# A change to a kernel

A Trainium2 kernel in raw Bass. Each change is traced through the code before it is run; then its result is given, and at the end why.

## The inputs

From the reference program:

~~~python
kernel_name = 'mk_lm_tower_d1_tok_ids1024_r4_34e422'
~~~

The reference program's inputs, by name, type and shape:

~~~text
x: int32 [16, 128]
L0_tok_level_emb: float32 [32, 256]
L0_attn_Wq: float32 [256, 256]
L0_attn_bq: float32 [256]
L0_attn_Wk: float32 [256, 64]
L0_attn_bk: float32 [64]
L0_attn_Wv: float32 [256, 64]
L0_attn_bv: float32 [64]
L0_attn_Wo: float32 [256, 256]
L0_attn_bo: float32 [256]
L0_ffn_W1: float32 [1024, 256]
L0_ffn_b1: float32 [1024]
L0_ffn_W2: float32 [256, 1024]
L0_ffn_b2: float32 [256]
~~~

## The kernel

This version passes the check below. Parts that the changes do not touch are left out, as marked.

~~~python
from contextlib import ExitStack
import concourse.bass as bass
from concourse import mybir
F32 = mybir.dt.float32
F32R = mybir.dt.float32r
BF16 = mybir.dt.bfloat16
I32 = mybir.dt.int32
ALU = mybir.AluOpType
ACT = mybir.ActivationFunctionType
AX_X = mybir.AxisListType.X
P = 128
OPEN_TOKENS = (40, 91, 123)
CLOSE_TOKENS = (41, 93, 125)
EMB_SCALE = 0.15
EPS = 1e-5
ABSENT = -1e30
def level_tower(nc, x, emb, Wq, bq, Wk, bk, Wv, bv, Wo, bo, W1, b1, W2, b2, out):
    B, S = x.shape
    L, D = emb.shape
    KVD = Wk.shape[1]
    HD = 16
    KV = KVD // HD
    G = D // HD // KV
    F = W1.shape[0]
    KC = D // P
    FC = F // P
    BG = P // L
    NG = B // BG
    HALF = NG // 2
    H2 = G // 2
    GB = BG * KV
    RH = HALF * P
    VW = KVD + KV
    SCALE = float(HD) ** -0.5
    assert S == P and L == 32 and D == 2 * P and G == 4 and KV == 4 and NG == 4 and F % P == 0
    ctx = ExitStack()
    with ctx:
        def sb(name, shape, dt=F32):
            return ctx.enter_context(nc.sbuf_tensor(name, shape, dt))
        def sem(name):
            return ctx.enter_context(nc.semaphore(name))
        pswt = [ctx.enter_context(nc.psum_tensor(f"pswt{i}", [P, 512], F32)) for i in range(2)]
        psmisc = [ctx.enter_context(nc.psum_tensor(f"psmisc{i}", [P, 512], F32)) for i in range(2)]
        psg = [ctx.enter_context(nc.psum_tensor(f"psg{i}", [P, 512], F32)) for i in range(NG)]
# ... lines 45 to 59 left out
        b1c = sb("b1c", [P, FC])
        w1 = sb("w1", [P, FC, D])
        w2 = sb("w2", [P, KC, F])
        identf = sb("identf", [P, P])
# ... lines 64 to 84 left out
        oh = sb("oh", [P, NG, S], F32R)
# ... lines 86 to 111 left out
        hb = sb("hb", [P, NG, D])
        st2 = sb("st2", [P, NG, 6])
        mv2 = sb("mv2", [P, NG, 2])
        ve2 = sb("ve2", [P, NG])
        rs2 = sb("rs2", [P, NG])
        xn2 = sb("xn2", [P, NG, D])
        xhi = sb("xhi", [P, KC, NG, P], F32R)
        xlo = sb("xlo", [P, KC, NG, P], F32R)
        asum = sb("asum", [P, 4])
        thr = sb("thr", [P, 2])
        aw = sb("aw", [P, 2, 2048])
        sg = sb("sg", [P, 2, 2048], BF16)
        tern = sb("tern", [P, 2, 2048], BF16)
        w1T = sb("w1T", [P, FC, KC, P], F32R)
        w2T = sb("w2T", [P, FC, D], F32R)
        NHB = 3
        hr = sb("hr", [P, NHB, RH])
        hh = sb("hh", [P, NHB, RH], F32R)
        hl = sb("hl", [P, NHB, RH], F32R)
        fin = sb("fin", [P, NG, D])
        fhi = sb("fhi", [P, NG, D], F32R)
        flo = sb("flo", [P, NG, D], F32R)
        osb = sb("osb", [P, NG, BG, D])
        d_tok, d_emb, d_wq, d_wk, d_wv, d_bq, d_bk, d_bv = (sem("d_" + n) for n in "tok emb wq wk wv bq bk bv".split())
        d_bo, d_b1, d_b2 = (sem("d_" + n) for n in "bo b1 b2".split())
        d_w1 = [sem(f"d_w1_{i}") for i in range(2)]
        d_w2 = [sem(f"d_w2_{i}") for i in range(2)]
        d_wo = [sem(f"d_wo_{i}") for i in range(4)]
        d_out = sem("d_out")
        c_ones = sem("c_ones")
        c_iota = sem("c_iota")
        c_misc = sem("c_misc")
        c_pnum = sem("c_pnum")
        c_ident = sem("c_ident")
        c_sel = sem("c_sel")
# ... lines 147 to 188 left out
        a_ms = sem("a_ms")
# ... lines 190 to 200 left out
        g_hb = sem("g_hb")
# ... lines 202 to 204 left out
        g_rs2 = sem("g_rs2")
        v_xn2 = sem("v_xn2")
        p_xT2 = sem("p_xT2")
        a_xhi = sem("a_xhi")
        v_xlo = sem("v_xlo")
        a_abs = sem("a_abs")
        a_sgn = sem("a_sgn")
        g_sgn = sem("g_sgn")
        p_gam = [sem(f"p_gam{i}") for i in range(2)]
        v_thr = sem("v_thr")
        v_tern = sem("v_tern")
        p_wt = sem("p_wt")
        a_wt = sem("a_wt")
        p_f1 = sem("p_f1")
        a_hr = sem("a_hr")
        v_hh = sem("v_hh")
        v_hl = sem("v_hl")
        p_f2 = sem("p_f2")
        p_acc = sem("p_acc")
        v_fin = sem("v_fin")
        v_fhi = sem("v_fhi")
        v_flo = sem("v_flo")
        p_out = sem("p_out")
        a_out = sem("a_out")
        v_out = sem("v_out")
        block = ctx.enter_context(nc.Block())
        w1_rows = W1.rearrange("(p j) d -> p j d", j=FC)
        w2_rows = W2.rearrange("(c p) f -> p c f", p=P)
        wo_rows = Wo.rearrange("(k a e d) n -> a e k d n", k=KV, a=2, e=H2)
        def halves(w, i):
            return w1[:, i * FC // 2:(i + 1) * FC // 2, :].rearrange("p j d -> p (j d)") if w == 0 else w2[:, i, :]
        @block.sync
        def _(sp):
            sp.dma_start(tok[:], x).then_inc(d_tok, 16)
            sp.dma_start(wk1[:], Wk.rearrange("(c p) n -> p c n", p=P)).then_inc(d_wk, 16)
            sp.dma_start(wq[:], Wq.rearrange("(c p) n -> p c n", p=P)).then_inc(d_wq, 16)
            sp.dma_start(bk1[:], bk.unsqueeze(0)).then_inc(d_bk, 16)
            sp.dma_start(brow[:], bq.unsqueeze(0)).then_inc(d_bq, 16)
            sp.dma_start(wv[:], Wv.rearrange("(c p) n -> p c n", p=P)).then_inc(d_wv, 16)
            sp.dma_start(bvr[:], bv.unsqueeze(0)).then_inc(d_bv, 16)
            for i in range(2):
                c = slice(i * FC // 2, (i + 1) * FC // 2)
                sp.dma_start(w1[:, c, :], w1_rows[:, c, :]).then_inc(d_w1[i], 16)
            for i in range(2):
                sp.dma_start(w2[:, i, :], w2_rows[:, i, :]).then_inc(d_w2[i], 16)
            for a in range(2):
                for e in range(H2):
                    sp.dma_start(wo[64 * a:64 * a + 64, e, :], wo_rows[a, e]).then_inc(d_wo[2 * a + e], 16)
            sp.dma_start(bo_bc[:], bo.unsqueeze(0).to_broadcast([P, D])).then_inc(d_bo, 16)
            sp.dma_start(b1c[:], b1.rearrange("(p j) -> p j", j=FC)).then_inc(d_b1, 16)
            sp.dma_start(b2_bc[:], b2.unsqueeze(0).to_broadcast([P, D])).then_inc(d_b2, 16)
            out_t = out.rearrange("b s d -> s b d")
            for g in range(NG):
                for e in range(2):
                    if e == 0:
                        sp.wait_ge(a_out, g + 1)
                    else:
                        sp.wait_ge(v_out, g + 1)
                    b0 = g * BG + 2 * e
                    sp.dma_start(out_t[:, b0:b0 + 2, :], osb[:, g, 2 * e:2 * e + 2, :]).then_inc(d_out, 16)
            sp.wait_ge(d_out, 16 * 2 * NG)
        @block.gpsimd
        def _(pool):
            nc.gpsimd.memset(sc0[:], 0.0).then_inc(c_scan, 1)
            nc.gpsimd.memset(sc1[:], 0.0).then_inc(c_scan, 1)
            pool.wait_ge(c_scan, 2)
            nc.gpsimd.memset(sc1[:].rearrange("b (s e) -> b s e", e=2)[:, :, 0:1], float(1 - L)).then_inc(c_scan, 1)
            nc.gpsimd.iota(pidx[:], pattern=[[0, 1]], base=0, channel_multiplier=1).then_inc(c_iota, 1)
            nc.gpsimd.iota(ridx[:], pattern=[[-1, P]], base=P, channel_multiplier=1).then_inc(c_iota, 1)
            nc.gpsimd.iota(jdx[:], pattern=[[1, GB]], base=0, channel_multiplier=0).then_inc(c_iota, 1)
            nc.gpsimd.memset(mhalf[:], -0.5).then_inc(c_misc, 1)
            nc.gpsimd.memset(ones[:], 1.0).then_inc(c_ones, 1)
            pool.wait_ge(v_ve1, 1)
            pool.wait_ge(c_misc, 1)
            nc.gpsimd.tensor_tensor(rs1[:], ve1[:], mhalf[:], ALU.pow).then_inc(g_rs1, 1)
            nc.gpsimd.memset(mxr[:].bitcast(F32), 0.0).then_inc(c_misc, 1)
            pool.wait_ge(v_vo, 2)
            pool.wait_ge(v_cpos, 2)
            for g in range(NG):
                bs = slice(g * BG, (g + 1) * BG)
                nc.gpsimd.tensor_tensor(voc[:, bs, :], vo[:].unsqueeze(1).to_broadcast([P, BG, VW]),
                                        cpos[:, bs].unsqueeze(2).to_broadcast([P, BG, VW]), ALU.mult).then_inc(g_voc, 1)
            for i in range(2):
                pool.wait_ge(d_w2[i], 16)
                nc.gpsimd.tensor_scalar(sg[:, 1, i * 1024:(i + 1) * 1024], halves(1, i), 0.0, 0.5,
                                        ALU.is_ge, ALU.subtract).then_inc(g_sgn, 1)
            pool.wait_ge(d_b2, 16)
            for h in range(NG // HALF):
                gs = range(h * HALF, (h + 1) * HALF)
                c = slice(h * HALF, (h + 1) * HALF)
                pool.wait_ge(v_ve2, (h + 1) * HALF)
                nc.gpsimd.tensor_tensor(rs2[:, c], ve2[:, c], mhalf[:].to_broadcast([P, HALF]), ALU.pow).then_inc(g_rs2, 1)
                for g in gs:
                    nc.gpsimd.tensor_tensor(hb[:, g, :], hq[:, g, :], b2_bc[:], ALU.add).then_inc(g_hb, 1)
        @block.scalar
        def _(act):
            act.dma_start(emb4[:], emb.unsqueeze(0).to_broadcast([BG, L, D])).then_inc(d_emb, 16)
            act.wait_ge(v_warm, 2)
            nc.scalar.activation(tiny[0:1, 1:2], tiny[0:1, 0:1], ACT.Exp).then_inc(a_table, 1)
            act.wait_ge(d_wk, 16)
            nc.scalar.activation(wk[:], wk1[:].unsqueeze(2).to_broadcast([P, KC, 2, KVD]), ACT.Copy).then_inc(a_wk, 1)
            act.wait_ge(d_bk, 16)
            nc.scalar.activation(bkr[:], bk1[:].unsqueeze(1).to_broadcast([1, 2, KVD]), ACT.Copy).then_inc(a_bkr, 1)
            act.wait_ge(d_wq, 16)
            for k in range(KC):
                nc.scalar.activation(wqh[:, k].rearrange("p h (k d) -> p h k d", k=KV),
                                     wq[:, k, :].rearrange("p (k h d) -> p h k d", k=KV, h=G), ACT.Copy).then_inc(a_wqh, 1)
            act.wait_ge(d_bq, 16)
            nc.scalar.activation(bqr[:].rearrange("p h (k d) -> p h k d", k=KV), brow[:].rearrange("p (k h d) -> p h k d", k=KV, h=G),
                                 ACT.Copy).then_inc(a_bqr, 1)
            act.wait_ge(p_xT1, 1)
            nc.scalar.activation(xT1[:], psmisc[0][:, 0:KC * P].rearrange("p (k n) -> p k n", k=KC), ACT.Copy).then_inc(a_xT1, 1)
            def magnitudes(w, i):
                act.wait_ge((d_w1, d_w2)[w][i], 16)
                nc.scalar.activation(aw[:, w, i * 1024:(i + 1) * 1024], halves(w, i), ACT.Abs,
                                     accum_out=asum[:, 2 * w + i:2 * w + i + 1]).then_inc(a_abs, 1)
            def signs(i):
                nc.scalar.activation(sg[:, 0, i * 1024:(i + 1) * 1024], halves(0, i), ACT.Sign).then_inc(a_sgn, 1)
            def weights_out(u):
                act.wait_ge(p_wt, u + 1)
                src = (pswt, psg)[u // 4][u % 2][:, :]
                j = 2 * (u % 4)
                if u < 4:
                    nc.scalar.activation(w1T[:, j:j + 2, :, :].rearrange("p j k f -> p (j k f)"), src, ACT.Copy).then_inc(a_wt, 1)
                else:
                    nc.scalar.activation(w2T[:, j:j + 2, :].rearrange("p j d -> p (j d)"), src, ACT.Copy).then_inc(a_wt, 1)
            def max_out(g):
                act.wait_ge(p_mt, g + 1)
                nc.scalar.activation(ms[:, g, :], psmisc[g % 2][0:64, 0:P], ACT.Copy).then_inc(a_ms, 1)
            def exps(g):
                act.wait_ge(p_et, g + 1)
                if g == 0:
                    act.wait_ge(v_cpos, 2)
                for b in range(BG):
                    n = g * BG + b
                    nc.scalar.activation(et[:, g, b, :], psg[g][:, b * P:(b + 1) * P], ACT.Exp,
                                         bias=cabs[:, n:n + 1]).then_inc(a_exp, 1)
            def ctx_out(g):
                act.wait_ge(p_cT, g + 1)
                src = psg[g][0:64, :].rearrange("p (b a e l) -> p a b e l", b=BG, a=2, e=H2)
                for a in range(2):
                    dst = cT[64 * a:64 * a + 64, g].rearrange("p e b l -> p b e l")
                    nc.scalar.activation(dst, src[:, a], ACT.Copy).then_inc(a_cT, 1)
            def x_hi(g):
                act.wait_ge(p_xT2, g + 1)
                nc.scalar.activation(xhi[:, :, g, :], psg[g][:, 0:KC * P].rearrange("p (k n) -> p k n", k=KC),
                                     ACT.Copy).then_inc(a_xhi, 1)
            def hidden(h, j):
                n = h * FC + j
                act.wait_ge(p_f1, n + 1)
                if n == 0:
                    act.wait_ge(d_b1, 16)
                if n >= NHB:
                    act.wait_ge(v_hl, n - NHB + 1)
                nc.scalar.activation(hr[:, n % NHB, :], pswt[n % 2][:, 0:RH], ACT.Relu, bias=b1c[:, j:j + 1]).then_inc(a_hr, 1)
            def result(g):
                for b in range(2):
                    act.wait_ge(p_out, g * BG + b + 1)
                    ins = nc.scalar.activation(osb[:, g, b, :], psg[b][:, 0:D], ACT.Copy)
                ins.then_inc(a_out, 1)
            magnitudes(0, 0)
            magnitudes(0, 1)
            signs(0)
            magnitudes(1, 0)
            max_out(0)
            signs(1)
            max_out(1)
            exps(0)
            max_out(2)
            exps(1)
            max_out(3)
            exps(2)
            magnitudes(1, 1)
            ctx_out(0)
            ctx_out(1)
            exps(3)
            weights_out(0)
            ctx_out(2)
            weights_out(1)
            ctx_out(3)
            weights_out(2)
            x_hi(0)
            x_hi(1)
            weights_out(3)
            hidden(0, 0)
            hidden(0, 1)
            for u in range(4, 8):
                weights_out(u)
            hidden(0, 2)
            x_hi(2)
            hidden(0, 3)
            x_hi(3)
            for j in range(4, FC):
                hidden(0, j)
            for j in range(4):
                hidden(1, j)
            result(0)
            hidden(1, 4)
            hidden(1, 5)
            result(1)
            hidden(1, 6)
            hidden(1, 7)
            result(2)
            result(3)
        @block.vector
        def _(dve):
            V = nc.vector
            V.memset(warm[:], 0.0).then_inc(v_warm, 1)
            V.memset(tiny[:], 0.0).then_inc(v_warm, 1)
            dve.wait_ge(c_iota, 1)
            V.tensor_scalar(pint[:, 0:1], pidx[:], L - 1, None, ALU.bitwise_and).then_inc(c_mod, 1)
            V.tensor_scalar(pint[:, 1:2], pidx[:], 4, KV - 1, ALU.logical_shift_right, ALU.bitwise_and).then_inc(c_mod, 1)
            V.tensor_scalar(pint[:, 2:3], pidx[:], 5, None, ALU.logical_shift_right).then_inc(c_mod, 1)
            dve.wait_ge(c_iota, 2)
            V.tensor_scalar(identf[:], ridx[:], float(P), None, ALU.is_equal).then_inc(c_ident, 1)
            dve.wait_ge(c_mod, 3)
            V.tensor_copy(pnum[:], pint[:]).then_inc(c_pnum, 1)
            dve.wait_ge(c_pnum, 1)
# ... lines 423 to 428 left out
            for i, t in enumerate(CLOSE_TOKENS):
                dve.wait_ge(v_cmp, i + 1)
                V.scalar_tensor_tensor(cmp[:, 3 + i, :], tok[:], float(t), cmp[:, i, :], ALU.is_equal, ALU.subtract).then_inc(v_pair, 1)
            dve.wait_ge(v_pair, 2)
            V.tensor_tensor(cmp[:, 6, :], cmp[:, 3, :], cmp[:, 4, :], ALU.add).then_inc(v_sum, 1)
            dve.wait_ge(d_emb, 16)
            V.bn_stats(st1[:], emb4[:]).then_inc(v_st1, 1)
            dve.wait_ge(v_pair, 3)
            dve.wait_ge(v_sum, 1)
            dve.wait_ge(c_scan, 3)
            V.tensor_tensor(sc0[:].rearrange("b (s e) -> b s e", e=2)[:, :, 0], cmp[:, 6, :], cmp[:, 5, :], ALU.add).then_inc(v_sum, 1)
            dve.wait_ge(v_st1, 1)
            V.bn_aggr(mv1[:], st1[:]).then_inc(v_mv1, 1)
            dve.wait_ge(v_mv1, 1)
            V.tensor_scalar(ve1[:], mv1[:, 1:2], EPS / EMB_SCALE ** 2, None, ALU.add).then_inc(v_ve1, 1)
            dve.wait_ge(v_sum, 2)
            V.tensor_tensor_scan(lev[:], sc0[:], sc1[:], 0.0, ALU.subtract, ALU.max).then_inc(v_lev, 1)
            dve.wait_ge(g_rs1, 1)
            V.tensor_scalar(xn1[:], emb4[:], mv1[:, 0:1], rs1[:, 0:1], ALU.subtract, ALU.mult).then_inc(v_xn1, 1)
            V.tensor_scalar(km[:], jdx[:, 0:KV], pnum[:, 1:2], None, ALU.is_equal).then_inc(c_bm, 1)
            V.tensor_scalar(bm[:], jdx[:, 0:KV], pnum[:, 2:3], None, ALU.is_equal).then_inc(c_bm, 1)
# ... lines 450 to 456 left out
            dve.wait_ge(p_lev, 1)
            V.tensor_scalar(oh[:].rearrange("p g s -> p (g s)"), pswt[0][:, :], pnum[:, 0:1], None, ALU.is_equal).then_inc(v_oh, 1)
            dve.wait_ge(v_oh, 1)
            V.tensor_reduce(cnt[:], oh[:].bitcast(F32), AX_X, ALU.add).then_inc(v_cnt, 1)
            dve.wait_ge(v_cnt, 1)
            V.tensor_scalar(neg[:], cnt[:], 0.5, ABSENT, ALU.is_lt, ALU.mult).then_inc(v_neg, 1)
# ... lines 463 to 471 left out
            dve.wait_ge(v_khi, 1)
            V.tensor_tensor(klo[:], ktm[:], khi[:].bitcast(F32), ALU.subtract).then_inc(v_klo, 1)
            dve.wait_ge(p_q, 1)
            V.tensor_copy(qs[0:64, :], psg[3][0:64, 0:P]).then_inc(v_qhi, 1)
            dve.wait_ge(v_qhi, 1)
            V.tensor_tensor(qs[64:P, :], psg[3][0:64, 0:P], qs[0:64, :].bitcast(F32), ALU.subtract).then_inc(v_qs, 1)
            dve.wait_ge(p_v, 1)
            V.tensor_tensor(vo[:, 0:KVD].rearrange("p (k d) -> p k d", k=KV),
# ... lines 480 to 482 left out
            dve.wait_ge(p_cnt, 1)
            V.tensor_copy(cpos[:], pswt[1][:, 0:B]).then_inc(v_cpos, 1)
            V.tensor_scalar(cabs[:], pswt[1][:, 0:B], 0.5, ABSENT, ALU.is_lt, ALU.mult).then_inc(v_cpos, 1)
            def threshold(w):
                dve.wait_ge(p_gam[w], 1)
                V.tensor_scalar(thr[:, w:w + 1], pswt[1][:, 500:501], 0.5 / (D * F), 0.5 * EPS,
                                ALU.mult, ALU.add).then_inc(v_thr, 1)
            def ternary(w, q):
                dve.wait_ge(v_thr, w + 1)
                dve.wait_ge((a_sgn, g_sgn)[w], q // 2 + 1)
                c = slice(512 * q, 512 * q + 512)
                V.scalar_tensor_tensor(tern[:, w, c], aw[:, w, c], thr[:, w:w + 1], sg[:, w, c], ALU.is_gt, ALU.mult).then_inc(v_tern, 1)
            def maxima(g):
                dve.wait_ge(p_s, g + 1)
                if g == 0:
                    dve.wait_ge(c_misc, 2)
                V.tensor_reduce(mx[:, g, :], psg[g][:, :].rearrange("p (n l) -> p n l", l=L), AX_X, ALU.max).then_inc(v_mx, 1)
                dve.wait_ge(v_mx, g + 1)
                V.tensor_copy(mxr[:, g, 0:GB], mx[:, g, :]).then_inc(v_mhi, 1)
                dve.wait_ge(v_mhi, g + 1)
                V.tensor_tensor(mxr[:, g, 32:32 + GB], mx[:, g, :], mxr[:, g, 0:GB].bitcast(F32), ALU.subtract).then_inc(v_mlo, 1)
            def normalise(g):
                dve.wait_ge(p_ctx, g + 1)
                src = psg[g][:, 0:BG * VW].rearrange("p (b v) -> p b v", b=BG)
                V.reciprocal(rec[:, g, :].rearrange("p (b k) -> p b k", b=BG), src[:, :, KVD:VW]).then_inc(v_rec, 1)
                dve.wait_ge(v_rec, g + 1)
                V.tensor_tensor(cn[:, g, :].rearrange("p (b k d) -> p b k d", b=BG, k=KV),
                                src[:, :, 0:KVD].rearrange("p b (k d) -> p b k d", k=KV),
                                rec[:, g, :].rearrange("p (b k) -> p b k", b=BG).unsqueeze(3).to_broadcast([P, BG, KV, HD]),
                                ALU.mult).then_inc(v_cn, 1)
            def table_bias():
                dve.wait_ge(d_bo, 16)
                V.scalar_tensor_tensor(eb[:], emb4[:], EMB_SCALE, bo_bc[:], ALU.mult, ALU.add).then_inc(v_eb, 1)
            def residual_stats(h):
                gs = range(h * HALF, (h + 1) * HALF)
                for g in gs:
                    dve.wait_ge(p_wo, g + 1)
                    if g == 0:
                        dve.wait_ge(v_eb, 1)
                    V.tensor_tensor(hq[:, g, :], psg[g][:, 0:D], eb[:], ALU.add).then_inc(v_hq, 1)
                for g in gs:
                    dve.wait_ge(v_hq, g + 1)
                    V.bn_stats(st2[:, g, :], hq[:, g, :]).then_inc(v_st2, 1)
                for g in gs:
                    dve.wait_ge(v_st2, g + 1)
                    V.bn_aggr(mv2[:, g, :], st2[:, g, :]).then_inc(v_mv2, 1)
                for g in gs:
                    dve.wait_ge(v_mv2, g + 1)
                    V.tensor_scalar(ve2[:, g:g + 1], mv2[:, g, 1:2], EPS, None, ALU.add).then_inc(v_ve2, 1)
            def norm_rows(g):
                dve.wait_ge(g_rs2, g // HALF + 1)
                V.tensor_scalar(xn2[:, g, :], hq[:, g, :], mv2[:, g, 0:1], rs2[:, g:g + 1], ALU.subtract, ALU.mult).then_inc(v_xn2, 1)
            def x_lo(g):
                dve.wait_ge(a_xhi, g + 1)
                V.tensor_tensor(xlo[:, :, g, :], psg[g][:, 0:KC * P].rearrange("p (k n) -> p k n", k=KC),
                                xhi[:, :, g, :].bitcast(F32), ALU.subtract).then_inc(v_xlo, 1)
            def hidden_split(h, j):
                n = h * FC + j
                dve.wait_ge(a_hr, n + 1)
                if n >= NHB:
                    dve.wait_ge(p_f2, n - NHB + 1)
                V.tensor_copy(hh[:, n % NHB, :], hr[:, n % NHB, :]).then_inc(v_hh, 1)
                dve.wait_ge(v_hh, n + 1)
                V.tensor_tensor(hl[:, n % NHB, :], hr[:, n % NHB, :], hh[:, n % NHB, :].bitcast(F32), ALU.subtract).then_inc(v_hl, 1)
            def final_rows(g):
                if g % HALF == 0:
                    dve.wait_ge(p_acc, g // HALF + 1)
                else:
                    dve.wait_ge(p_f2, FC * (g // HALF + 1))
                dve.wait_ge(g_hb, g + 1)
                V.tensor_tensor(fin[:, g, :], psmisc[g % 2][:, 0:D], hb[:, g, :], ALU.add).then_inc(v_fin, 1)
                dve.wait_ge(v_fin, g + 1)
                V.tensor_copy(fhi[:, g, :], fin[:, g, :]).then_inc(v_fhi, 1)
                dve.wait_ge(v_fhi, g + 1)
                V.tensor_tensor(flo[:, g, :], fin[:, g, :], fhi[:, g, :].bitcast(F32), ALU.subtract).then_inc(v_flo, 1)
            def result(g):
                for b in range(2, BG):
                    dve.wait_ge(p_out, g * BG + b + 1)
                    ins = V.tensor_copy(osb[:, g, b, :], psg[b][:, 0:D])
                ins.then_inc(v_out, 1)
            maxima(0)
            maxima(1)
            maxima(2)
            maxima(3)
            threshold(0)
            ternary(0, 0)
            normalise(0)
            normalise(1)
            ternary(0, 1)
            table_bias()
            ternary(0, 2)
            normalise(2)
            residual_stats(0)
            threshold(1)
            normalise(3)
            ternary(0, 3)
            norm_rows(0)
            norm_rows(1)
            ternary(1, 0)
            ternary(1, 1)
            x_lo(0)
            x_lo(1)
            ternary(1, 2)
            ternary(1, 3)
            residual_stats(1)
            hidden_split(0, 0)
            norm_rows(2)
            hidden_split(0, 1)
            norm_rows(3)
            hidden_split(0, 2)
            x_lo(2)
            hidden_split(0, 3)
            x_lo(3)
            for j in range(4, FC):
                hidden_split(0, j)
            hidden_split(1, 0)
            final_rows(0)
            final_rows(1)
            for j in range(1, 4):
                hidden_split(1, j)
            result(0)
            hidden_split(1, 4)
            hidden_split(1, 5)
            result(1)
            hidden_split(1, 6)
            hidden_split(1, 7)
            final_rows(2)
            result(2)
            final_rows(3)
            result(3)
        @block.tensor
        def _(pe):
            mm = nc.tensor.matmul
            def warm_up(n):
                for _ in range(n):
                    mm(psg[0][:, :], warm[:, 0:P], warm[:], start=True, stop=True)
            pe.wait_ge(v_warm, 1)
            warm_up(11)
            pe.wait_ge(v_lev, 1)
            pe.wait_ge(c_sel, 1)
            levels = lev[:].rearrange("b (s e) -> b s e", e=2)[:, :, 1]
            for g in range(NG):
                ins = mm(pswt[0][:, g * S:(g + 1) * S], selb[:, g * P:(g + 1) * P], levels, start=True, stop=True)
            ins.then_inc(p_lev, 1)
            warm_up(1)
            pe.wait_ge(v_xn1, 1)
            pe.wait_ge(c_ident, 1)
            for k in range(KC):
                ins = nc.tensor.transpose(psmisc[0][:, k * P:(k + 1) * P], xn1[:, k * P:(k + 1) * P], identf[:])
            ins.then_inc(p_xT1, 1)
            warm_up(3)
            pe.wait_ge(a_xT1, 1)
# ... lines 635 to 638 left out
            pe.wait_ge(c_ones, 1)
            mm(psmisc[1][:, 0:L], bkr[:].rearrange("p r n -> p (r n)"), ones[0:1, 0:L], start=False, stop=True).then_inc(p_k, 1)
            pe.wait_ge(a_wqh, KC)
            for h in range(G):
# ... lines 643 to 646 left out
            for h in range(G):
                ins = mm(psg[3][0:64, h * L:(h + 1) * L], bqr[:, h], ones[0:1, 0:L], start=False, stop=True, skip_group_check=True)
            ins.then_inc(p_q, 1)
            pe.wait_ge(d_wv, 16)
            for k in range(KC):
                mm(psg[2][:, 0:KVD], xT1[:, k, :], wv[:, k, :], start=(k == 0), stop=False)
            pe.wait_ge(d_bv, 16)
            mm(psg[2][:, 0:KVD], ones[0:1, :], bvr[:], start=False, stop=True).then_inc(p_v, 1)
            warm_up(2)
            pe.wait_ge(v_cb, 1)
            pe.wait_ge(c_rep, 1)
            mm(pswt[1][:, 0:B], rep[:], cb[:].rearrange("p g b -> p (g b)"), start=True, stop=True).then_inc(p_cnt, 1)
            def scores(g):
                if g == 0:
                    pe.wait_ge(v_qs, 1)
                    pe.wait_ge(v_klo, 1)
                    pe.wait_ge(v_neg, 1)
                    pe.wait_ge(c_ident, 2)
                if g == 2:
                    pe.wait_ge(v_vo, 1)
                mm(psg[g][:, :], qs[:], khi[:].unsqueeze(1).to_broadcast([P, BG, P]), start=True, stop=False)
                mm(psg[g][:, :], qs[:], klo[:].unsqueeze(1).to_broadcast([P, BG, P]), start=False, stop=False)
                mm(psg[g][:, :], neg[:, g:g + 1].to_broadcast([P, P]),
                   identb[:].rearrange("p (b l) -> p b l", b=BG).unsqueeze(2).to_broadcast([P, BG, KV, L]),
                   start=False, stop=True).then_inc(p_s, 1)
            def max_t(g):
                pe.wait_ge(v_mlo, g + 1)
                if g >= 2:
                    pe.wait_ge(a_ms, g - 1)
                nc.tensor.transpose(psmisc[g % 2][0:64, 0:P], mxr[:, g, :].bitcast(F32),
                                    identf[:]).then_inc(p_mt, 1)
            def exponents(g):
                rhs = qs[:].unsqueeze(1).to_broadcast([P, BG, P])
                mm(psg[g][:, :], khi[:], rhs, start=True, stop=False)
                mm(psg[g][:, :], klo[:], rhs, start=False, stop=True)
                pe.wait_ge(a_ms, g + 1)
                pe.wait_ge(c_sel, 2)
                for b in range(BG):
                    ins = mm(psg[g][:, b * P:(b + 1) * P], sel4[:, b * P:(b + 1) * P], ms[:, g, :], start=False, stop=True,
                             skip_group_check=True)
                ins.then_inc(p_et, 1)
            def context(g):
                pe.wait_ge(g_voc, g + 1)
                pe.wait_ge(a_exp, BG * (g + 1))
                for b in range(BG):
                    ins = mm(psg[g][:, b * VW:(b + 1) * VW], et[:, g, b, :], voc[:, g * BG + b, :], start=True, stop=True)
                ins.then_inc(p_ctx, 1)
            def context_t(g):
                pe.wait_ge(v_cn, g + 1)
                for b in range(BG):
                    ins = nc.tensor.transpose(psg[g][0:64, b * P:(b + 1) * P], cn[:, g, b * KVD:(b + 1) * KVD], identf[:])
                ins.then_inc(p_cT, 1)
            def out_proj(g):
                pe.wait_ge(a_cT, 2 * (g + 1))
                if g == 0:
                    for i in range(4):
                        pe.wait_ge(d_wo[i], 16)
                for e in range(H2):
                    ins = mm(psg[g][:, 0:D], cT[:, g, e].rearrange("p b l -> p (b l)"), wo[:, e, :], start=(e == 0), stop=(e == H2 - 1))
                ins.then_inc(p_wo, 1)
            def rows_t(g):
                pe.wait_ge(v_xn2, g + 1)
                for k in range(KC):
                    ins = nc.tensor.transpose(psg[g][:, k * P:(k + 1) * P], xn2[:, g, k * P:(k + 1) * P], identf[:])
                ins.then_inc(p_xT2, 1)
            def abs_total(w):
                pe.wait_ge(a_abs, 2 * (w + 1))
                if w == 0:
                    pe.wait_ge(v_cpos, 2)
                else:
                    pe.wait_ge(v_thr, 1)
                for i in range(2):
                    ins = mm(pswt[1][:, 500:501], ones[:], asum[:, 2 * w + i:2 * w + i + 1], start=(i == 0), stop=(i == 1))
                ins.then_inc(p_gam[w], 1)
            def weights_t(u):
                w, i = divmod(u, 4)
                if w == 0:
                    pe.wait_ge(v_tern, i + 1)
                    if u == 1:
                        pe.wait_ge(v_thr, 2)
                    elif u >= 2:
                        pe.wait_ge(a_wt, u - 1)
                elif i < 2:
                    pe.wait_ge(v_tern, 8)
                    pe.wait_ge(v_xlo, i + 1)
                    pe.wait_ge(c_ident, 3)
                else:
                    pe.wait_ge(a_wt, u - 1)
                for jj in range(2):
                    for k in range(KC):
                        j = 2 * i + jj
                        if w == 0:
                            src = tern[:, 0, j * D + k * P:j * D + (k + 1) * P]
                        else:
                            src = tern[:, 1, k * F:(k + 1) * F].rearrange("p (f j) -> p j f", j=FC)[:, j]
                        ins = mm((pswt, psg)[w][u % 2][:, (jj * KC + k) * P:(jj * KC + k + 1) * P], src, (identb, ident2)[w][:],
                                 start=True, stop=True)
                ins.then_inc(p_wt, 1)
            def ffn1(h, j):
                n = h * FC + j
                if n < 2:
                    pe.wait_ge(a_wt, 3 + n)
                elif n == 2:
                    pe.wait_ge(a_wt, 4)
                if j == 0:
                    pe.wait_ge(v_xlo, HALF * (h + 1))
                if n >= 2:
                    pe.wait_ge(a_hr, n - 1)
                for m, part in enumerate((xhi, xlo)):
                    for k in range(KC):
                        ins = mm(pswt[n % 2][:, 0:RH], w1T[:, j, k, :], part[:, k, HALF * h:HALF * (h + 1), :].rearrange("p g n -> p (g n)"),
                                 start=(m == 0 and k == 0), stop=(m == 1 and k == KC - 1))
                ins.then_inc(p_f1, 1)
            def ffn2(h, j):
                n = h * FC + j
                pe.wait_ge(v_hl, n + 1)
                if h == 0 and j % 2 == 0:
                    pe.wait_ge(a_wt, 5 + j // 2)
                if j == 0:
                    if h == 0:
                        pe.wait_ge(a_ms, 4)
                    else:
                        pe.wait_ge(v_fin, 2)
                for r in range(HALF):
                    for m, part in enumerate((hh, hl)):
                        ins = mm(psmisc[r][:, 0:D], part[:, n % NHB, r * P:(r + 1) * P], w2T[:, j, :],
                                 start=(j == 0 and m == 0), stop=(j == FC - 1 and m == 1))
                    if j == FC - 1 and r == 0:
                        ins.then_inc(p_acc, 1)
                ins.then_inc(p_f2, 1)
            def spread(g):
                pe.wait_ge(v_flo, g + 1)
                if g == 0:
                    pe.wait_ge(v_xlo, NG)
                for b in range(BG):
                    if g > 0:
                        pe.wait_ge((a_out, v_out)[b // 2], g)
                    q = slice(L * b, L * (b + 1))
                    mm(psg[b][:, 0:D], oh[q, g, :], fhi[q, g, :], start=True, stop=False)
                    mm(psg[b][:, 0:D], oh[q, g, :], flo[q, g, :], start=False, stop=True).then_inc(p_out, 1)
            scores(0)
            scores(1)
            scores(2)
            max_t(0)
            scores(3)
            abs_total(0)
            max_t(1)
            exponents(0)
            max_t(2)
            exponents(1)
            max_t(3)
            exponents(2)
            context(0)
            context(1)
            exponents(3)
# ... lines 802 to 805 left out
            out_proj(1)
            abs_total(1)
            context(3)
            weights_t(0)
            context_t(2)
            weights_t(1)
            context_t(3)
            weights_t(2)
            out_proj(2)
            out_proj(3)
            rows_t(0)
            rows_t(1)
            weights_t(3)
            ffn1(0, 0)
            ffn1(0, 1)
            for u in range(4, 8):
                weights_t(u)
            ffn1(0, 2)
            ffn2(0, 0)
            ffn1(0, 3)
            rows_t(2)
            ffn2(0, 1)
            ffn1(0, 4)
            rows_t(3)
            ffn2(0, 2)
            for j in range(5, FC):
                ffn1(0, j)
                ffn2(0, j - 2)
            ffn2(0, FC - 2)
            ffn1(1, 0)
            ffn2(0, FC - 1)
            ffn1(1, 1)
            for j in range(2, 4):
                ffn1(1, j)
                ffn2(1, j - 2)
            spread(0)
            for j in range(4, 6):
                ffn1(1, j)
                ffn2(1, j - 2)
            spread(1)
            for j in range(6, FC):
                ffn1(1, j)
                ffn2(1, j - 2)
            ffn2(1, FC - 2)
            ffn2(1, FC - 1)
            spread(2)
            spread(3)
_INS = ["x", "L0_tok_level_emb", "L0_attn_Wq", "L0_attn_bq", "L0_attn_Wk", "L0_attn_bk", "L0_attn_Wv", "L0_attn_bv",
        "L0_attn_Wo", "L0_attn_bo", "L0_ffn_W1", "L0_ffn_b1", "L0_ffn_W2", "L0_ffn_b2"]
def kernel(**inputs):
    import numpy as _np
    import concourse.bacc as _bacc
    from concourse import mybir as _mybir
    from concourse.bass_utils import run_bass_kernel_spmd as _run
    nc = _bacc.Bacc("TRN2", target_bir_lowering=False, num_devices=1)
    arrays, args = {}, []
    for name in _INS:
        a = _np.ascontiguousarray(inputs[name])
        arrays[f"in_{name}_dram"] = a
        args.append(nc.dram_tensor(f"in_{name}_dram", a.shape, _mybir.dt.from_np(a.dtype), kind="ExternalInput").ap())
    shape = tuple(inputs["x"].shape) + (inputs["L0_tok_level_emb"].shape[1],)
    args.append(nc.dram_tensor("out_0_dram", shape, _mybir.dt.float32, kind="ExternalOutput").ap())
# ... lines 868 to 871 left out
~~~

## The check

Each version is built for the chip and then run in the instruction-level simulator with its race detector on. The run must end, and the outputs must be finite and agree with the reference within bounds. A version can fail by a data race, a semaphore race, a deadlock, NaN or inf, wrong values, a read of memory that it has not written, or a refusal by the build. The simulator fills memory that was never written with NaN and refuses most reads of bytes that still belong to an earlier tile.

## Change 1, to the kernel above

~~~diff
--- before.py
+++ after.py
@@ -124,11 +124,11 @@
         tern = sb("tern", [P, 2, 2048], BF16)
         w1T = sb("w1T", [P, FC, KC, P], F32R)
         w2T = sb("w2T", [P, FC, D], F32R)
-        NHB = 3
-        hr = sb("hr", [P, NHB, RH])
-        hh = sb("hh", [P, NHB, RH], F32R)
-        hl = sb("hl", [P, NHB, RH], F32R)
-        fin = sb("fin", [P, NG, D])
+        NHR = 4
+        NH = 2 * FC
+        hr = sb("hr", [P, NHR, RH])
+        hh = sb("hh", [P, NH, RH], F32R)
+        hl = sb("hl", [P, NH, RH], F32R)
         fhi = sb("fhi", [P, NG, D], F32R)
         flo = sb("flo", [P, NG, D], F32R)
         osb = sb("osb", [P, NG, BG, D])
@@ -217,12 +217,10 @@
         a_wt = sem("a_wt")
         p_f1 = sem("p_f1")
         a_hr = sem("a_hr")
-        v_hh = sem("v_hh")
+        a_hh = sem("a_hh")
         v_hl = sem("v_hl")
-        p_f2 = sem("p_f2")
         p_acc = sem("p_acc")
-        v_fin = sem("v_fin")
-        v_fhi = sem("v_fhi")
+        a_fhi = sem("a_fhi")
         v_flo = sem("v_flo")
         p_out = sem("p_out")
         a_out = sem("a_out")
@@ -354,14 +352,16 @@
                 act.wait_ge(p_f1, n + 1)
                 if n == 0:
                     act.wait_ge(d_b1, 16)
-                if n >= NHB:
-                    act.wait_ge(v_hl, n - NHB + 1)
-                nc.scalar.activation(hr[:, n % NHB, :], pswt[n % 2][:, 0:RH], ACT.Relu, bias=b1c[:, j:j + 1]).then_inc(a_hr, 1)
+                if n >= NHR:
+                    act.wait_ge(v_hl, n - NHR + 1)
+                nc.scalar.activation(hr[:, n % NHR, :], pswt[n % 2][:, 0:RH], ACT.Relu, bias=b1c[:, j:j + 1]).then_inc(a_hr, 1)
+                nc.scalar.activation(hh[:, n, :], pswt[n % 2][:, 0:RH], ACT.Relu, bias=b1c[:, j:j + 1]).then_inc(a_hh, 1)
+            def final_hi(g):
+                act.wait_ge(p_acc, g + 1)
+                nc.scalar.activation(fhi[:, g, :], psmisc[g % 2][:, 0:D], ACT.Copy).then_inc(a_fhi, 1)
             def result(g):
-                for b in range(2):
-                    act.wait_ge(p_out, g * BG + b + 1)
-                    ins = nc.scalar.activation(osb[:, g, b, :], psg[b][:, 0:D], ACT.Copy)
-                ins.then_inc(a_out, 1)
+                act.wait_ge(p_out, g * BG + 2)
+                nc.scalar.activation(osb[:, g, 0:2, :].rearrange("p b d -> p (b d)"), psg[2 * (g % 2)][:, :], ACT.Copy).then_inc(a_out, 1)
             magnitudes(0, 0)
             magnitudes(0, 1)
             signs(0)
@@ -388,22 +388,30 @@
             weights_out(3)
             hidden(0, 0)
             hidden(0, 1)
-            for u in range(4, 8):
-                weights_out(u)
             hidden(0, 2)
+            weights_out(4)
+            weights_out(5)
+            hidden(0, 3)
+            weights_out(6)
+            hidden(0, 4)
+            weights_out(7)
+            hidden(0, 5)
             x_hi(2)
-            hidden(0, 3)
             x_hi(3)
-            for j in range(4, FC):
-                hidden(0, j)
-            for j in range(4):
+            hidden(0, 6)
+            hidden(0, 7)
+            hidden(1, 0)
+            final_hi(0)
+            final_hi(1)
+            for j in range(1, 5):
                 hidden(1, j)
             result(0)
-            hidden(1, 4)
             hidden(1, 5)
+            hidden(1, 6)
             result(1)
-            hidden(1, 6)
             hidden(1, 7)
+            final_hi(2)
+            final_hi(3)
             result(2)
             result(3)
         @block.vector
@@ -536,40 +544,27 @@
                 dve.wait_ge(a_xhi, g + 1)
                 V.tensor_tensor(xlo[:, :, g, :], psg[g][:, 0:KC * P].rearrange("p (k n) -> p k n", k=KC),
                                 xhi[:, :, g, :].bitcast(F32), ALU.subtract).then_inc(v_xlo, 1)
-            def hidden_split(h, j):
+            def hidden_lo(h, j):
                 n = h * FC + j
                 dve.wait_ge(a_hr, n + 1)
-                if n >= NHB:
-                    dve.wait_ge(p_f2, n - NHB + 1)
-                V.tensor_copy(hh[:, n % NHB, :], hr[:, n % NHB, :]).then_inc(v_hh, 1)
-                dve.wait_ge(v_hh, n + 1)
-                V.tensor_tensor(hl[:, n % NHB, :], hr[:, n % NHB, :], hh[:, n % NHB, :].bitcast(F32), ALU.subtract).then_inc(v_hl, 1)
-            def final_rows(g):
-                if g % HALF == 0:
-                    dve.wait_ge(p_acc, g // HALF + 1)
-                else:
-                    dve.wait_ge(p_f2, FC * (g // HALF + 1))
-                dve.wait_ge(g_hb, g + 1)
-                V.tensor_tensor(fin[:, g, :], psmisc[g % 2][:, 0:D], hb[:, g, :], ALU.add).then_inc(v_fin, 1)
-                dve.wait_ge(v_fin, g + 1)
-                V.tensor_copy(fhi[:, g, :], fin[:, g, :]).then_inc(v_fhi, 1)
-                dve.wait_ge(v_fhi, g + 1)
-                V.tensor_tensor(flo[:, g, :], fin[:, g, :], fhi[:, g, :].bitcast(F32), ALU.subtract).then_inc(v_flo, 1)
+                dve.wait_ge(a_hh, n + 1)
+                V.tensor_tensor(hl[:, n, :], hr[:, n % NHR, :], hh[:, n, :].bitcast(F32), ALU.subtract).then_inc(v_hl, 1)
+            def final_lo(g):
+                dve.wait_ge(a_fhi, g + 1)
+                V.tensor_tensor(flo[:, g, :], psmisc[g % 2][:, 0:D], fhi[:, g, :].bitcast(F32), ALU.subtract).then_inc(v_flo, 1)
             def result(g):
-                for b in range(2, BG):
-                    dve.wait_ge(p_out, g * BG + b + 1)
-                    ins = V.tensor_copy(osb[:, g, b, :], psg[b][:, 0:D])
-                ins.then_inc(v_out, 1)
+                dve.wait_ge(p_out, g * BG + 4)
+                V.tensor_copy(osb[:, g, 2:4, :].rearrange("p b d -> p (b d)"), psg[2 * (g % 2) + 1][:, :]).then_inc(v_out, 1)
             maxima(0)
             maxima(1)
             maxima(2)
             maxima(3)
             threshold(0)
             ternary(0, 0)
+            ternary(0, 1)
+            table_bias()
             normalise(0)
             normalise(1)
-            ternary(0, 1)
-            table_bias()
             ternary(0, 2)
             normalise(2)
             residual_stats(0)
@@ -585,30 +580,29 @@
             ternary(1, 2)
             ternary(1, 3)
             residual_stats(1)
-            hidden_split(0, 0)
+            hidden_lo(0, 0)
+            hidden_lo(0, 1)
             norm_rows(2)
-            hidden_split(0, 1)
             norm_rows(3)
-            hidden_split(0, 2)
+            hidden_lo(0, 2)
+            hidden_lo(0, 3)
             x_lo(2)
-            hidden_split(0, 3)
             x_lo(3)
             for j in range(4, FC):
-                hidden_split(0, j)
-            hidden_split(1, 0)
-            final_rows(0)
-            final_rows(1)
-            for j in range(1, 4):
-                hidden_split(1, j)
+                hidden_lo(0, j)
+            hidden_lo(1, 0)
+            final_lo(0)
+            final_lo(1)
+            for j in range(1, 5):
+                hidden_lo(1, j)
             result(0)
-            hidden_split(1, 4)
-            hidden_split(1, 5)
+            hidden_lo(1, 5)
+            hidden_lo(1, 6)
             result(1)
-            hidden_split(1, 6)
-            hidden_split(1, 7)
-            final_rows(2)
+            hidden_lo(1, 7)
+            final_lo(2)
+            final_lo(3)
             result(2)
-            final_rows(3)
             result(3)
         @block.tensor
         def _(pe):
@@ -751,39 +745,43 @@
                 if j == 0:
                     pe.wait_ge(v_xlo, HALF * (h + 1))
                 if n >= 2:
-                    pe.wait_ge(a_hr, n - 1)
+                    pe.wait_ge(a_hh, n - 1)
                 for m, part in enumerate((xhi, xlo)):
                     for k in range(KC):
                         ins = mm(pswt[n % 2][:, 0:RH], w1T[:, j, k, :], part[:, k, HALF * h:HALF * (h + 1), :].rearrange("p g n -> p (g n)"),
                                  start=(m == 0 and k == 0), stop=(m == 1 and k == KC - 1))
                 ins.then_inc(p_f1, 1)
-            def ffn2(h, j):
-                n = h * FC + j
+            def residual(g):
+                pe.wait_ge(g_hb, g + 1)
+                if g == 0:
+                    pe.wait_ge(a_ms, 4)
+                if g >= HALF:
+                    pe.wait_ge(v_flo, g - HALF + 1)
+                mm(psmisc[g % HALF][:, 0:D], identf[:], hb[:, g, :], start=True, stop=False)
+            def ffn2(j, g):
+                n = g // HALF * FC + j
+                r = g % HALF
                 pe.wait_ge(v_hl, n + 1)
-                if h == 0 and j % 2 == 0:
+                if g < HALF and j % 2 == 0:
                     pe.wait_ge(a_wt, 5 + j // 2)
-                if j == 0:
-                    if h == 0:
-                        pe.wait_ge(a_ms, 4)
-                    else:
-                        pe.wait_ge(v_fin, 2)
-                for r in range(HALF):
-                    for m, part in enumerate((hh, hl)):
-                        ins = mm(psmisc[r][:, 0:D], part[:, n % NHB, r * P:(r + 1) * P], w2T[:, j, :],
-                                 start=(j == 0 and m == 0), stop=(j == FC - 1 and m == 1))
-                    if j == FC - 1 and r == 0:
-                        ins.then_inc(p_acc, 1)
-                ins.then_inc(p_f2, 1)
+                for m, part in enumerate((hh, hl)):
+                    ins = mm(psmisc[r][:, 0:D], part[:, n, r * P:(r + 1) * P], w2T[:, j, :],
+                             start=False, stop=(j == FC - 1 and m == 1))
+                if j == FC - 1:
+                    ins.then_inc(p_acc, 1)
             def spread(g):
                 pe.wait_ge(v_flo, g + 1)
                 if g == 0:
+                    pe.wait_ge(a_wt, 8)
+                elif g == 1:
                     pe.wait_ge(v_xlo, NG)
                 for b in range(BG):
-                    if g > 0:
-                        pe.wait_ge((a_out, v_out)[b // 2], g)
+                    if g >= 2:
+                        pe.wait_ge((a_out, v_out)[b // 2], g - 1)
                     q = slice(L * b, L * (b + 1))
-                    mm(psg[b][:, 0:D], oh[q, g, :], fhi[q, g, :], start=True, stop=False)
-                    mm(psg[b][:, 0:D], oh[q, g, :], flo[q, g, :], start=False, stop=True).then_inc(p_out, 1)
+                    o = psg[2 * (g % 2) + b // 2][:, (b % 2) * D:(b % 2 + 1) * D]
+                    mm(o, oh[q, g, :], fhi[q, g, :], start=True, stop=False)
+                    mm(o, oh[q, g, :], flo[q, g, :], start=False, stop=True).then_inc(p_out, 1)
             scores(0)
             scores(1)
             scores(2)
@@ -818,36 +816,54 @@
             weights_t(3)
             ffn1(0, 0)
             ffn1(0, 1)
-            for u in range(4, 8):
-                weights_t(u)
+            residual(0)
+            residual(1)
             ffn1(0, 2)
+            weights_t(4)
+            weights_t(5)
+            ffn1(0, 3)
+            weights_t(6)
+            ffn1(0, 4)
+            weights_t(7)
+            ffn1(0, 5)
+            rows_t(2)
+            rows_t(3)
             ffn2(0, 0)
-            ffn1(0, 3)
-            rows_t(2)
             ffn2(0, 1)
-            ffn1(0, 4)
-            rows_t(3)
+            ffn1(0, 6)
+            ffn2(1, 0)
+            ffn2(1, 1)
+            ffn1(0, 7)
+            for j in range(2, 6):
+                ffn2(j, 0)
+                ffn2(j, 1)
+            ffn1(1, 0)
+            ffn2(6, 0)
+            ffn2(7, 0)
+            ffn2(6, 1)
+            ffn2(7, 1)
+            ffn1(1, 1)
+            ffn1(1, 2)
+            ffn1(1, 3)
+            residual(2)
             ffn2(0, 2)
-            for j in range(5, FC):
-                ffn1(0, j)
-                ffn2(0, j - 2)
-            ffn2(0, FC - 2)
-            ffn1(1, 0)
-            ffn2(0, FC - 1)
-            ffn1(1, 1)
-            for j in range(2, 4):
-                ffn1(1, j)
-                ffn2(1, j - 2)
+            ffn2(1, 2)
             spread(0)
-            for j in range(4, 6):
-                ffn1(1, j)
-                ffn2(1, j - 2)
+            ffn1(1, 4)
+            ffn1(1, 5)
+            ffn2(2, 2)
+            ffn2(3, 2)
+            residual(3)
             spread(1)
-            for j in range(6, FC):
-                ffn1(1, j)
-                ffn2(1, j - 2)
-            ffn2(1, FC - 2)
-            ffn2(1, FC - 1)
+            ffn1(1, 6)
+            ffn2(4, 2)
+            ffn1(1, 7)
+            ffn2(5, 2)
+            ffn2(0, 3)
+            ffn2(6, 2)
+            ffn2(7, 2)
+            for j in range(1, FC):
+                ffn2(j, 3)
             spread(2)
             spread(3)
 _INS = ["x", "L0_tok_level_emb", "L0_attn_Wq", "L0_attn_bq", "L0_attn_Wk", "L0_attn_bk", "L0_attn_Wv", "L0_attn_bv",
~~~

### Trace

1. The hunks, in order.
   - Buffers: `hr` goes from 3 slots to `NHR = 4`. `hh` and `hl` go to `NH = 16` slots, and `fin` goes.
   - Semaphores: `v_hh`, `p_f2`, `v_fin` and `v_fhi` go; `a_hh` and `a_fhi` come.
   - ScalarE: `hidden` writes `hr` and `hh` from `pswt[n % 2]`. `final_hi` writes `fhi` from `psmisc[g % 2]`. `result` copies a whole bank, `psg[2 * (g % 2)]`. The call order changes.
   - VectorE: `hidden_lo`, `final_lo`, and a whole-bank `result` from `psg[2 * (g % 2) + 1]`. `ternary(0, 1)` and `table_bias` move earlier.
   - TensorE: `ffn1` waits on `a_hh`. `residual(g)` opens the `psmisc` group with `hb`. `ffn2(j, g)` is per row block. `spread` puts two blocks in each `psg` bank. The call order changes.

2. Space. With RH = 256 a slot is 1 KiB. `hr` adds 1 KiB, `hh` and `hl` add 13 KiB each, and `fin` gives back 4 KiB: 23 KiB net. The total cannot be formed, since allocation lines are left out. The printed large buffers sum to roughly 150 KiB against about 208 usable.

3. `hidden` and `hidden_lo`. Can `hr` be overwritten early? At n = 4, slot 0 waits `v_hl` 1, the subtraction for n = 0. At n = 15, slot 3 waits `v_hl` 12, the one for n = 11. `hh[:, n, :]` is written once for each n in 0..15, so the removed `p_f2` wait protected a reuse that no longer exists. The subtraction waits both `a_hr` and `a_hh`.

4. `pswt` reuse. `ffn1` at n = 2 waits `a_hh` 1 and at n = 15 waits `a_hh` 14. Is the `hr` read of the same bank covered too? The Trainium skill's PSUM page states that the ScalarE queue is strict FIFO, and the `hr` activation precedes the `hh` one. The first two trips still wait `a_wt` 3 and 4, so `weights_out(2)` and `weights_out(3)` have left the banks.

5. `residual` and `ffn2`. Who owns `psmisc`? `residual(0)` waits `a_ms` 4, so the last max transposes are read out; `residual(1)` follows on the same queue. `residual(2)` waits `v_flo` 1 and `residual(3)` waits `v_flo` 2, after `final_lo` has read the bank, itself after `a_fhi`. `hb` is guarded by `g_hb`, `identf` by the earlier `c_ident` wait. The residual matmul has `start=True`, every `ffn2` has `start=False`, and the two interleaved groups sit in separate banks. Each group gets the residual plus 16 products, as `fin` did. `p_acc` rises in the order g = 0, 1, 2, 3, matching `final_hi`'s `g + 1`.

6. `w2T` reads. `ffn2(0, 0)` waits `a_wt` 5, and `ffn2(6, 0)` waits `a_wt` 8. Later g = 2 and 3 calls follow on the same queue, so no unwritten weight is read.

7. Deadlock, traced across queues.
   - ScalarE's `hidden(0, 4)` needs `v_hl` 1. VectorE reaches it after `x_lo(1)`, `ternary(1, 3)` and `residual_stats(1)`, none of which needs anything later.
   - `rows_t(2)` needs `norm_rows(2)`, which sits behind `hidden_lo(0, 1)` only. `x_lo(2)` needs `x_hi(2)`, which ScalarE issues after `hidden(0, 5)`, and `ffn1(0, 5)` precedes `rows_t(2)`.
   - `ffn1(1, 3)` is n = 11 and waits `a_hh` 10, behind `final_hi(1)`; its `p_acc` 2 comes from `ffn2(7, 1)`, already issued.
   - `result(0)` on both engines waits for `spread(0)`, whose waits are `v_flo` 1 and `a_wt` 8. `ffn2(7, 2)` needs `v_hl` 16, behind VectorE's `result(1)`, whose `p_out` 8 comes from the earlier `spread(1)`.
   - At the end, `final_hi(3)` waits `p_acc` 4 before `spread(2)` is needed. No cycle appears.

8. The moved `ternary(0, 1)` needs `v_thr` 1 and `a_sgn` 1, both from early work; `table_bias` needs only a DMA and `emb4`. Neither is reached too early.

9. `psg` lifetimes. `spread(0)` uses banks 0 and 1; `a_wt` 8 covers the `weights_out` reads there. `spread(1)` uses banks 2 and 3; `v_xlo` 4 covers `x_lo(3)`, which itself waited for `a_xhi`. `spread(2)` waits `a_out` 1 and `v_out` 1, `spread(3)` waits 2. Readers are apart from the writer: ScalarE reads the first bank of a pair after `p_out` 4g + 2 while blocks 2 and 3 go to the second.

10. Does the second `start=True` in a bank spoil the first block? In `spread(0)`, b = 0 writes columns 0..255 with fhi then flo, closing its group. b = 1 then clears the bits, not the data, and writes columns 256..511. In program order the sums stand.

11. Do b = 0 and b = 1 run in that order inside the array? The operands are `oh[q, g, :]` and `fhi[q, g, :]` with `q = slice(L * b, L * (b + 1))`: partitions 0..31 for b = 0, 32..63 for b = 1. Each contracts over 32 rows, so they are row tiles 0 and 32, which overlap in time. Step 10's program order is thus no protection between the two blocks. Before, `psg[b]` gave each row tile its own bank. Now `o = psg[2 * (g % 2) + b // 2]` is the same bank for b = 0 and 1, and for b = 2 and 3, over all four quadrants. For g = 0 and 1 no wait stands between the flo matmul of b = 0 and the fhi matmul of b = 1. For g = 2 and 3 the wait is on `a_out` or `v_out` of an earlier result, which does not order the pair.

12. The PSUM page of the Trainium skill says that different row tiles may not access one bank at once, that software must order them, and that disjoint columns do not help: such writes were measured to raise the collision error, here with 256 columns each. No line in `spread` closes this; `p_out` is never waited on by TensorE.

13. Values, slots, counts and queue order all hold. The finding is the unordered row-tile writes into one bank, present in every `spread`. What stays uncertain is whether the race detector follows row tiles within one TensorE queue; if not, the outputs would be right. The forecast is a PSUM bank conflict, held with moderate confidence.

Verdict before the run: it fails with a data race (chance of passing: 42 in 100).

### Result

The version failed with a data race.

~~~text
PsumBankConflict: PSUM bank conflict (core 0): PE WRITE(psg0) and the earlier PE WRITE(psg0) both use PSUM bank 4, partitions 0-31, and nothing orders them: the earlier instruction is PE instruction #255 and engine PE is only synchronized with PE instructions through #240. PSUM collision: two Tensor Engine matmuls from different row tiles (stationary operands at SBUF partitions 0 and 32, tiling mode 32x128) write the same PSUM bank quadrant (partitions 0-127 and 0-127) without ordering. The PE array runs different row tiles of one tiling mode concurrently; on trn2 this is NRT error 1004 (PSUM_COLLISION) at 4 or more fp32 columns per matmul and silently wrong sums at 1-2 columns.
Prior Instruction I-927 :  PE Matmult out=[dt.float32@psg0_set:[[512, 128], [1, 256]]] in=[dt.float32r@flo_set:[[1024, 32], [1, 256]], dt.float32r@oh_set:[[512, 32], [1, 128]]] start_tensor_calc=False stop_tensor_calc=True tile_size=(32, 128) tile_position=(0, 0)  update:S[p_out]++1
Current Instruction I-928 :  PE Matmult out=[dt.float32@psg0_set+256:[[512, 128], [1, 256]]] in=[dt.float32r@fhi_set+32768:[[1024, 32], [1, 256]], dt.float32r@oh_set+16384:[[512, 32], [1, 128]]] start_tensor_calc=True stop_tensor_calc=False tile_size=(32, 128) tile_position=(32, 0) 
~~~

## Trying a fix

Step 11 found it: I-927 is the flo matmul of b = 0, row tile 0, and I-928 the fhi matmul of b = 1, row tile 32, both in `psg0`. PE's synchronization reaches #240, short of #255. Odd blocks need a completion wait, keeping the shared bank.

~~~diff
--- before.py
+++ after.py
@@ -780,4 +780,6 @@
                         pe.wait_ge((a_out, v_out)[b // 2], g - 1)
                     q = slice(L * b, L * (b + 1))
+                    if b % 2 == 1:
+                        pe.wait_ge(p_out, g * BG + b)
                     o = psg[2 * (g % 2) + b // 2][:, (b % 2) * D:(b % 2 + 1) * D]
                     mm(o, oh[q, g, :], fhi[q, g, :], start=True, stop=False)
~~~

Before block b of `spread(g)`, `p_out` has had `g * BG + b` increments issued, the last on the flo matmul of b - 1. Waiting for them orders both bank pairs in every spread. The count needs nothing issued later, so no cycle arises; readers' thresholds stay unchanged. Bank reuse across spreads already passes through `a_out` and `v_out`. Remaining risk is a later fault or a value error that this early stop hid; the trace suggests neither. Chance of passing: 90 in 100.

The patched version passed the check.

The run confirms that, with this wait, every block pair sharing a bank passes the checker and the values agree; the patched version was not run on a chip. The wait cures the fault, since `p_out` rises on the earlier block's completed `flo` matmul. It gives up the overlap of the two row tiles in each bank, while the two-block layout and whole-bank copies stay.

## Why change 1 failed

The deciding rule is on the Trainium skill's PSUM page: different row tiles may not access one bank at once, and software must order them. Before the change, `psg[b][:, 0:D]` gave each row tile a bank of its own, so no wait was needed between the blocks of one `spread`.

A chip can meet this fault too: the page reports error 1004 at 4 or more fp32 columns per matmul. This kernel on a chip: not run.

The trace in hindsight. The forecast before the first run was right, and step 11 decided it.

Two steps are false in part. Step 12 says that "disjoint columns do not help" and that "such writes were measured". The PSUM page reports the disjoint-column measurement for pairs of different engines; the measurement for two row tiles is stated for one bank × quadrant, by the column count per matmul. Its bank-wide rule and the message, which flags offsets 0 and +256, still carry the conclusion. In step 7, "behind `hidden_lo(0, 1)` only" leaves out that `norm_rows(2)` also waits for `g_rs2` 2, which GpSimd raises after `v_ve2` 4 from `residual_stats(1)`; that wait closes no cycle.

The result settles the doubt in step 13: the checker does follow row tiles within the TensorE queue. The pass of the patched version agrees with the other waits as traced and shows that the space left open in step 2 suffices.

To carry over. When a change packs outputs of matmuls whose operands start at different 32-partition offsets into one PSUM bank, check for a completion wait between those row tiles; neither disjoint columns nor TensorE program order supplied one here.
